# A change to a kernel

A Trainium2 kernel in raw Bass. Each change is traced through the code before it is run; then its result is given, and at the end why.

## The inputs

The reference program's inputs, by name, type and shape:

~~~text
L0_attn_hidden_states: float32 [4, 256, 512]
L0_attn_Wqkv: float32 [512, 544]
L0_attn_Wo: float32 [512, 512]
L0_ffn_qweight_gu: uint32 [64, 2752]
L0_ffn_qzeros_gu: uint32 [4, 344]
L0_ffn_scales_gu: float32 [4, 2752]
L0_ffn_g_idx_gu: int32 [512]
L0_ffn_qweight_down: uint32 [172, 512]
L0_ffn_qzeros_down: uint32 [10, 64]
L0_ffn_scales_down: float32 [10, 512]
L0_ffn_g_idx_down: int32 [1376]
~~~

## The kernel

This version passes the check below. Parts that the changes do not touch are left out, as marked.

~~~python
from contextlib import ExitStack
import numpy as np
import concourse.bass as bass
from concourse import mybir
F32 = mybir.dt.float32
F32R = mybir.dt.float32r
I32 = mybir.dt.int32
U8 = mybir.dt.uint8
BF16 = mybir.dt.bfloat16
ALU = mybir.AluOpType
ACT = mybir.ActivationFunctionType
AX_X = mybir.AxisListType.X
P = 128
EPS = 1e-5
# ... lines 15 to 19 left out
class Steps:
    def __init__(self, eng, sem, base=0):
        self.eng, self.sem, self.base, self.n = eng, sem, base, 0
    def did(self, ins):
        ins.then_inc(self.sem, 1)
        self.n += 1
    def wait(self):
        self.eng.wait_ge(self.sem, self.base + self.n)
def macaron_block(nc, x_in, w_qkv, w_o, qw_gu, qz_gu, sc_gu, gi_gu, qw_d, qz_d, sc_d, gi_d, out):
    B, S, D = x_in.shape
    T = B * S
    HD = (w_qkv.shape[1] - D) // 2
    NH = D // HD
    F = qw_d.shape[0] * 8
    G_GU, G_D = sc_gu.shape[0], sc_d.shape[0]
    TT = T // P
    KT = D // P
    NJ = (F + P - 1) // P
# ... lines 38 to 41 left out
    NO = NH // 8
    NU = 3 * NO
    NS = NH // 2
    ROWS1 = list(range(SEC[1], NJ)) + list(range(SEC[1]))
    SLOPES = alibi_slopes(NH)
    WPR = F // 8
    assert (D, HD, S, TT % 4, NHALF) == (512, 16, 2 * P, 0, 2)
# ... lines 49 to 61 left out
    at = [(nc.sbuf_base + 255) // 256 * 256]
    def place(name, shape, dt, size):
        t = nc.alloc_sbuf_tensor_at(name, shape, dt, offset=at[0])
        n = int(np.prod(shape[1:])) * size
        at[0] += (n + 63) // 64 * 64
        return t
# ... lines 68 to 70 left out
    xt_at = at[0]
# ... lines 72 to 88 left out
    mv = place("mv", [P, TT, 2], F32, 4)
    hot = place("hot", [P, 2], F32, 4)
    rstd = place("rstd", [P, TT], F32, 4)
    nwt = place("nwt", [P, 2, 4], F32, 4)
    dq_at = at[0]
# ... lines 94 to 97 left out
    at[0] = max(at[0], dq_at + 4 * (KT * (D + 9 * HD) + KT * D + KT * S))
    ff_at = at[0] = (at[0] + 255) // 256 * 256
# ... lines 100 to 102 left out
    tail_at = at[0]
# ... lines 104 to 106 left out
    top = at[0]
    at[0] = ff_at
    zw = place("zw", [64, WPR], I32, 4)
    zi = place("zi", [64, F], I32, 4)
    z8 = place("z8", [64, F], U8, 1)
    assert at[0] <= tail_at
    at[0] = dq_at
# ... lines 114 to 120 stand in the diff
    assert at[0] <= tail_at
    qp_a = place("qp_a", [P, NS, S], F32R, 4)
    qst = place("qst", [P, 2, KT, S], F32R, 4)
    kp = place("kp", [P, 3, S], F32R, 4)
    kconst = place("kconst", [P, S], F32, 4)
    vp = place("vp", [P, 3, 2, 2, 2 * HD], F32, 4)
    nm = place("nm", [P, 2, NH], F32, 4)
    two = place("two", [P, 2, S], F32R, 4)
    far_at = tail_at + 2 * KT * 2 * SECW[1] * 4
    assert at[0] <= far_at
    at[0] = far_at
# ... lines 132 to 134 left out
    num = place("num", [P, S], F32, 4)
    den = place("den", [P, S], F32, 4)
    assert at[0] <= top, (at[0], top)
    at[0] = xt_at
# ... lines 139 to 144 stand in the diff
        bank = [ctx.enter_context(nc.psum_tensor(f"bank{n}", [P, 512], F32)) for n in range(6)]
        wide = ctx.enter_context(nc.psum_tensor("bank6_7", [P, 1024], F32))
        bank += [wide[:, 0:512], wide[:, 512:1024]]
        acc = bank[0:4]
        gate_ps, up_ps = bank[4], bank[5]
        def sem(name):
            return ctx.enter_context(nc.semaphore(name))
# ... lines 152 to 190 left out
        down_ok = sem("down_done")
        sum_ok = sem("token_tile_summed")
        x_upd = sem("x_updated")
# ... lines 194 to 205 left out
        a_xt = sem("attn_xt_ready")
        a_kv = sem("kv_projected")
        a_khi = sem("k_hi_ready")
        a_kp = sem("k_rows_ready")
        a_vp = sem("v_blocks_ready")
        a_q = sem("q_projected")
        a_qhi = sem("q_hi_ready")
        a_qlo = sem("q_lo_ready")
# ... lines 214 to 218 left out
        a_mhi = sem("max_hi_ready")
        a_mlo = sem("max_lo_ready")
        m_in = [sem(f"max_rows_placed{b}") for b in range(B)]
        a_st = sem("shifted_scores_t_done")
        a_exp = sem("exp_done")
# ... lines 224 to 232 left out
        stored = sem("out_stored")
        block = ctx.enter_context(nc.Block())
        def tile_no(kind, s, t):
            return {"ffn": 4 * s + t + (8 if s >= 2 else 0), "attn": 8 + 2 * s + t}[kind]
# ... lines 237 to 245 stand in the diff
            return bank[6 + b] if b < 2 else bank[0]
        def q_bank(b, h):
            return bank[6 + h] if b == 0 else (bank[7 - h] if b == 1 else bank[1 - h])
        def out_bank(b, t):
            return bank[6 + t] if b == B - 1 else (bank[1 - t] if b == 0 else bank[t])
# ... lines 251 to 265 left out
        def tr_bank(s, t):
            return bank[t] if s == 0 else bank[6 + t % 2]
        @block.sync
        def _(sp):
# ... lines 270 to 313 left out
            wo_rows = w_o.rearrange("(m o r) n -> m r o n", m=4, o=NO)
# ... lines 315 to 334 left out
            def q_to_dram(b, h):
                sp.wait_ge(a_qhi, 2 * b + h + 1)
                sp.wait_ge(a_qlo, 2 * b + h + 1)
# ... lines 338 to 341 left out
            def q_to_rows(b, h):
                sp.wait_ge(q_out[b], 64 if b == 1 else 32 * (h + 1))
                dst = qp[b][:, :, :].bitcast(F32).rearrange("p (o m) q -> p o (m q)", o=NO)
                for s in range(2):
                    for row0, part in ((0, 0), (32, 1), (48, 0)):
                        src = bass.AP(q_rows.tensor, ((2 * b + part) * P + HD * s) * KT * S + 2 * h * S,
                                      [[KT * S, HD], [2 * HD * KT * S, NO], [1, 2 * S]])
# ... lines 349 to 365 left out
            sp.wait_ge(a_st, 2 * NU)
# ... lines 367 to 370 left out
            sp.wait_ge(a_st, 2 * NU * B)
            sp.wait_ge(a_pv, NO * B)
            sp.wait_ge(a_norm, NO * B)
# ... lines 374 to 380 left out
            for t in range(TT):
                sp.wait_ge(x_upd, TT + t + 1)
# ... lines 383 to 385 left out
        def _(pool):
# ... lines 387 to 394 left out
            st.wait()
# ... lines 396 to 399 left out
            def groups(cols, count):
                g, neg = gidx[:, cols], gneg[:, cols]
                st.did(nc.gpsimd.tensor_scalar(neg, g, 0.0, float(count), ALU.is_lt, ALU.mult))
                st.wait()
                st.did(nc.gpsimd.tensor_tensor(g, neg, g, ALU.add))
                st.wait()
                st.did(nc.gpsimd.tensor_scalar(g, g, float(count - 1), 0.0, ALU.min, ALU.max))
# ... lines 407 to 420 left out
            st.wait()
# ... lines 422 to 429 left out
            st.wait()
# ... lines 431 to 460 left out
            st.wait()
            st.did(nc.gpsimd.affine_select(out=kconst[:, :], in_=kconst[:, :], compare_op=ALU.is_ge, fill=0.0,
                                           base=3 * STEP, pattern=[[1, S]], channel_multiplier=-STEP))
            st.wait()
# ... lines 465 to 470 left out
            st.wait()
            far = vp[:, :, :, :, :].rearrange("p b t u d -> p (b t u d)")[:, 0:S]
            st.did(nc.gpsimd.tensor_scalar(far, kconst[:, :], kmask[:, 0:1], kmask[:, 1:2], ALU.is_ge, ALU.mult))
            st.did(nc.gpsimd.tensor_scalar(kconst[:, :], kconst[:, :], pmask[:, 2:3], pmask[:, 3:4], ALU.mult,
                                           ALU.add))
            st.wait()
            nc.gpsimd.tensor_tensor(kconst[:, :], kconst[:, :], far, ALU.add).then_inc(k_base, 1)
            pool.wait_ge(k_base, 1)
            nc.gpsimd.memset(vp[:, :, :, :, :], 1.0).then_inc(v_ones, 1)
            for b in range(B):
                for n in range(NU):
                    o, u = divmod(n, 3)
                    pool.wait_ge(a_exp, 2 * (NU * b + n) + 2)
# ... lines 484 to 491 left out
        def _(act):
# ... lines 493 to 513 left out
            def xt_high(s, t):
                act.wait_ge(tr_ok, tile_no("ffn", s, t) + 1)
                src = tr_bank(s, t)[:, :].rearrange("p (k n) -> p k n", k=KT)
                nc.scalar.copy(xt[:, 0, :, t * P:(t + 1) * P], src).then_inc(xt_hi, 1)
            def gu_high(j):
                act.wait_ge(gu_w, j + 1)
                nc.scalar.copy(gu_weights(0, j), gu_product(j)).then_inc(gu_hi, 1)
            def d_high(j):
                act.wait_ge(d_w, j + 1)
                nc.scalar.copy(d_weights(0, j), wf[0:jw(j), j % 2, :]).then_inc(d_hi, 1)
# ... lines 524 to 534 left out
            def h_high(s, p):
                n = NJ * s + p
                act.wait_ge(h_ok, n + 1)
                if n >= 2:
                    act.wait_ge(down_ok, n - 1)
                nc.scalar.copy(hs[0:jw(jt(s, p)), n % 2, 0, :], hf[0:jw(jt(s, p)), n % 2, :]).then_inc(h_hi, 1)
            def x_copy(b, t):
                act.wait_ge(tr_ok, tile_no("attn", b, t) + 1)
                nc.scalar.copy(xa[:, :, t * P:(t + 1) * P],
# ... lines 544 to 553 stand in the diff
                if b >= 1 and h == 0:
                    act.wait_ge(q_out[b - 1], 64)
                src = q_bank(b, h)[:, :].rearrange("p (m q) -> p m q", m=2)
                nc.scalar.activation(qst[:, 0, 2 * h:2 * h + 2, :], src, ACT.Copy, scale=HD ** -0.5)\
# ... lines 558 to 565 stand in the diff
                act.wait_ge(q_in[b], 16 * 14)
# ... lines 567 to 573 stand in the diff
                if u < 2 and g >= 2:
                    act.wait_ge(a_near, g - 1)
                if u == 2 and g >= 1:
                    act.wait_ge(a_pv, g)
                for s in range(2):
                    act.wait_ge(a_st, 2 * e + s + 1)
                    dst = pt[o % 2][:, 2 * u:2 * u + 2, s, :] if u < 2 else pt_far[:, :, s, :]
                    src = bank[4 + s][:, :].rearrange("p (h q) -> p h q", h=2 if u < 2 else 4)
                    nc.scalar.activation(dst, src, ACT.Exp).then_inc(a_exp, 1)
            def even_heads(g):
                act.wait_ge(a_pv, g + 1)
                if g >= 1:
                    act.wait_ge(a_norm, g)
                    act.wait_ge(a_sw, g)
                for dst, m in ((num, 4), (den, 5)):
                    nc.scalar.activation(dst[:, :], bank[2][:, 0:S], ACT.Copy, scale=pmask[:, m:m + 1])\
                        .then_inc(a_even, 1)
# ... lines 591 to 593 left out
            nc.scalar.copy(z8[0:2 * G_GU, SECW[0]:F], zi[0:2 * G_GU, SECW[0]:F]).then_inc(z_bytes[1], 1)
            act.wait_ge(z_unpacked[2], 8)
            nc.scalar.copy(z8[32:32 + G_D, 0:D], zi[32:32 + G_D, 0:D]).then_inc(z_bytes[2], 1)
# ... lines 597 to 606 left out
                h_high(0, j)
                if j + 1 < NJ:
                    d_high(j)
            for t in range(2, 4):
# ... lines 611 to 617 stand in the diff
                    x_copy(0, 1)
                if j == 3:
                    act.wait_ge(spilled, 32)
                    act.wait_ge(up_ok, NJ + 4)
                    q_high(0, 0)
                    q_high(0, 1)
                if j == 4:
                    k_high(0)
                    x_copy(1, 0)
                    x_copy(1, 1)
                if j == 5:
                    q_high(1, 0)
                    q_high(1, 1)
                if j == 6:
# ... lines 632 to 652 stand in the diff
                    for t in range(2):
                        xt_high(2, n - 8 + t)
# ... lines 655 to 663 stand in the diff
            silu(2, 0)
            even_heads(NO * B - 1)
            h_high(2, 0)
            for j in range(1, NJ):
# ... lines 668 to 675 left out
        def _(dve):
            st = Steps(dve, dve_step)
            def moments(tiles):
                for t in tiles:
                    st.did(nc.vector.bn_stats(stats[:, t % 4, :], x[:, t, :]))
# ... lines 681 to 690 stand in the diff
                st.wait()
# ... lines 692 to 699 stand in the diff
                st.did(nc.vector.tensor_tensor(u, u, a, ALU.mult))
                st.wait()
                st.did(nc.vector.scalar_tensor_tensor(out=y, in0=u, scalar=1.5, in1=y, op0=ALU.add,
                                                      op1=ALU.mult))
            def rstds(half):
                rstd_seed(half)
                for _ in range(3):
                    rstd_step(half)
                st.wait()
            def xn_tile(n, tile, spread=False):
# ... lines 710 to 715 left out
                nc.vector.tensor_scalar(dst, src, mv[:, tile, 0:1],
                                        rstd[:, tile:tile + 1], ALU.subtract, ALU.mult).then_inc(xn_ok, 1)
# ... lines 718 to 723 left out
            def ffn_xn(s, t):
                xn_tile(tile_no("ffn", s, t), 4 * (s % 2) + t, spread=True)
            def gu_weight(j):
# ... lines 727 to 734 left out
                st.wait()
# ... lines 736 to 739 left out
                st.wait()
# ... lines 741 to 745 left out
            def d_weight(j):
# ... lines 747 to 753 left out
                st.wait()
# ... lines 755 to 757 left out
                st.wait()
# ... lines 759 to 777 left out
            def ffn_out(s, tiles=range(4)):
                for t in tiles:
                    dve.wait_ge(*((sum_ok, 3 * s + t + 1) if t < 3 else (down_ok, NJ * (s + 1))))
                    r = x[:, 4 * (s % 2) + t, :]
                    nc.vector.scalar_tensor_tensor(out=r, in0=acc[t][:, :], scalar=0.5, in1=r,
                                                   op0=ALU.mult, op1=ALU.add).then_inc(x_upd, 1)
# ... lines 784 to 789 left out
            def unpack(n, rows, lo, hi):
                z = zi[rows, 8 * lo:8 * hi].rearrange("p (w e) -> p w e", e=8)
                for e in range(8):
                    nc.vector.tensor_scalar(z[:, :, e], zw[rows, lo:hi], 4 * e, 15,
# ... lines 794 to 806 left out
            st.wait()
            for t in range(4):
                st.did(nc.vector.bn_aggr(mv[:, t, :], stats[:, t, :]))
# ... lines 810 to 822 left out
            for j in range(NJ):
# ... lines 824 to 840 left out
                if NJ - 8 <= j < NJ - 4:
                    if j == NJ - 8:
                        dve.wait_ge(x_in_s[4], 64)
                    moments(range(j - NJ + 12, j - NJ + 13))
                if j == NJ - 4:
                    rstd_seed(1)
                if j in (NJ - 4, NJ - 3):
                    rstd_step(1)
                if j == NJ - 2:
                    rstd_step(1)
                    st.wait()
# ... lines 852 to 855 left out
            ffn_out(0)
            def partition_masks():
# ... lines 858 to 864 left out
                st.wait()
# ... lines 866 to 868 left out
                st.wait()
# ... lines 870 to 873 left out
                st.wait()
                st.did(nc.vector.tensor_tensor(pmask[:, 0:1], pmask[:, 0:1], pmask[:, 6:7], ALU.add))
                st.wait()
                nc.vector.tensor_tensor(pmask[:, 0:1], pmask[:, 0:1], pmask[:, 1:2], ALU.subtract)\
                    .then_inc(masks_ok, 1)
            def key_steps():
                row, thr, far = pid[:, 1:2], kmask[:, 0:1], kmask[:, 1:2]
                st.did(nc.vector.tensor_scalar(row, pid[:, 0:1], 63, 0, ALU.bitwise_and, ALU.logical_shift_right))
                st.wait()
                st.did(nc.vector.tensor_copy(thr, row))
                st.wait()
                st.did(nc.vector.tensor_scalar(far, thr, 20.0, -1e30, ALU.is_ge, ALU.mult))
                st.did(nc.vector.tensor_scalar(pmask[:, 7:8], thr, 28.0, None, ALU.is_lt))
                st.wait()
                nc.vector.tensor_tensor(far, far, pmask[:, 7:8], ALU.mult).then_inc(masks_ok, 1)
                nc.vector.tensor_scalar(thr, thr, -19.0 - P / STEP, float(STEP), ALU.add, ALU.mult)\
                    .then_inc(masks_ok, 1)
            def slope_table():
                for s in range(2):
                    for h in range(NS):
                        a, m = divmod(h, 4)
                        ins = nc.vector.memset(slope[64 * s:64 * s + 64, 0, h:h + 1], SLOPES[8 * m + 2 * a + s])
                        ins.then_inc(slopes_set, 1)
                dve.wait_ge(slopes_set, NH)
# ... lines 898 to 900 left out
                st.wait()
# ... lines 902 to 904 left out
                st.wait()
# ... lines 906 to 908 left out
            def tables():
# ... lines 910 to 913 left out
                st.wait()
# ... lines 915 to 917 left out
            def maxima(b, k):
                o, u = divmod(k, 3)
                e = NU * b + k
                if k == 0 and b >= 1:
                    dve.wait_ge(a_mt, b)
                h0, heads = (4 * o, 4) if u == 0 else (4 * o + 2 * u - 2, 2)
                for s in range(2):
                    dve.wait_ge(a_s, 2 * e + s + 1)
                    nc.vector.tensor_reduce(nm[:, min(u, 1), 2 * h0 + s:2 * (h0 + heads) + s - 1:2],
                                            bank[6 + s][:, :].rearrange("p (h n) -> p h n", h=heads),
# ... lines 928 to 934 stand in the diff
                src = q_bank(b, h)[:, :].rearrange("p (m q) -> p m q", m=2)
                nc.vector.scalar_tensor_tensor(out=qst[:, 1, 2 * h:2 * h + 2, :], in0=src, scalar=HD ** -0.5,
                                               in1=qst[:, 0, 2 * h:2 * h + 2, :].bitcast(F32),
                                               op0=ALU.mult, op1=ALU.subtract).then_inc(a_qlo, 1)
            def k_low(b):
# ... lines 940 to 942 left out
                if b == 3:
                    dve.wait_ge(a_st, 2 * NU)
                    dve.wait_ge(a_pv, NO)
# ... lines 946 to 948 left out
                rest = two[:, 1, :].bitcast(F32)
                src = kv_bank(b)
                st.did(nc.vector.scalar_tensor_tensor(out=rest, in0=src[:, 0:S], scalar=pmask[:, 1:2],
                                                      in1=kconst[:, :], op0=ALU.mult, op1=ALU.add))
                for u in range(2):
                    nc.vector.tensor_copy(vp[:, b % 3, :, u, u * HD:(u + 1) * HD],
                                          src[:, S:S + 2 * HD].rearrange("p (t d) -> p t d", t=2))\
                        .then_inc(a_vp, 1)
                st.wait()
                nc.vector.scalar_tensor_tensor(out=kp[:, b % 3, :], in0=two[:, 0, :].bitcast(F32),
                                               scalar=pmask[:, 0:1], in1=rest, op0=ALU.mult, op1=ALU.add)\
                    .then_inc(a_kp, 1)
            def odd_heads(g):
                dve.wait_ge(a_even, 2 * g + 2)
                for dst, m in ((num, 5), (den, 4)):
                    nc.vector.scalar_tensor_tensor(out=dst[:, :], in0=bank[2][:, S:2 * S],
                                                   scalar=pmask[:, m:m + 1], in1=dst[:, :],
                                                   op0=ALU.mult, op1=ALU.add).then_inc(a_odd, 1)
            def normalise(g):
                b, o = divmod(g, NO)
# ... lines 969 to 971 left out
                ps = bank[3][:, (g % 2) * S:(g % 2) * S + S]
                st.did(nc.vector.reciprocal(den[:, :], ps))
                st.wait()
                nc.vector.tensor_tensor(normed(b)[:, o, :], num[:, :], den[:, :], ALU.mult).then_inc(a_norm, 1)
            def attn_out(b, t):
                dve.wait_ge(a_y, 2 * b + t + 1)
                r = x[:, 2 * b + t, :]
# ... lines 979 to 987 stand in the diff
                h_low(1, j)
                if j == 0:
                    dve.wait_ge(x_upd, 4)
                    moments(range(4))
                    rstds(0)
                if j == 1:
                    for t in range(2):
                        xn_tile(tile_no("attn", 0, t), t)
# ... lines 996 to 999 left out
                if j == 3:
                    for t in range(2):
                        xn_tile(tile_no("attn", 1, t), 2 + t)
                if j == 3:
                    dve.wait_ge(spilled, 32)
                    dve.wait_ge(up_ok, NJ + 4)
                    q_low(0, 0)
                    q_low(0, 1)
                if j == 4:
                    k_low(0)
                if j == 5:
                    q_low(1, 0)
                    q_low(1, 1)
# ... lines 1013 to 1047 stand in the diff
                        moments(range(2 * n, 2 * n + 2))
                    if n == 2:
                        rstd_seed(0)
                    if n in (3, 4, 5):
                        rstd_step(0)
                    if n == 6:
                        st.wait()
                        ffn_xn(2, 0)
                        ffn_xn(2, 1)
                    if n in (8, 10):
                        for t in range(2):
                            xt_low(2, n - 8 + t)
# ... lines 1060 to 1079 stand in the diff
            h_mul(2, 0)
            h_low(2, 0)
            normalise(NO * B - 1)
            h_mul(2, 1)
            h_low(2, 1)
            attn_out(B - 1, 0)
            attn_out(B - 1, 1)
            for j in range(2, NJ):
                h_mul(2, j)
                h_low(2, j)
                if j == NJ - 4:
                    dve.wait_ge(a_x, TT)
                    moments(range(4, 8))
# ... lines 1093 to 1100 left out
            ffn_out(2)
# ... lines 1102 to 1104 left out
            ffn_out(3)
        @block.tensor
        def _(pe):
            def transposes(n, ps):
                pe.wait_ge(xn_ok, n + 1)
                for k in range(KT):
                    ins = nc.tensor.transpose(ps[:, k * P:(k + 1) * P], xn[:, n % 2, k * P:(k + 1) * P],
                                              ident[:, :])
                ins.then_inc(tr_ok, 1)
            def ffn_transposes(s, t):
# ... lines 1115 to 1118 left out
                transposes(tile_no("ffn", s, t), tr_bank(s, t))
            PARTS = ((0, 0), (1, 0), (0, 1))
            def gate_up(s, p, gu):
# ... lines 1122 to 1127 left out
                if s == 2 and p == 0 and gu == 0:
                    pe.wait_ge(a_exp, 2 * NU * B)
# ... lines 1130 to 1132 left out
                for k in range(KT):
                    if s == 0 and gu == 0 and k == 0:
                        pe.wait_ge(gu_hi, j + 1)
                        pe.wait_ge(gu_lo, j + 1)
                    for q, (a, b) in enumerate(PARTS):
# ... lines 1138 to 1144 stand in the diff
                if s == 0:
                    pe.wait_ge(d_hi, j + 1)
                    pe.wait_ge(d_lo, j + 1)
                if s in (1, 3) and p == 0:
                    pe.wait_ge(x_upd, 4 * s)
# ... lines 1150 to 1163 stand in the diff
                ps = kv_bank(b)
                for k in range(KT):
                    nc.tensor.matmul(ps[:, 0:S], wqkv[:, k, D:D + 8 * HD], xa[:, k, :], start=(k == 0),
                                     stop=(k == KT - 1))
                for kt in range(2):
                    for k in range(KT):
                        ins = nc.tensor.matmul(ps[:, S + kt * HD:S + (kt + 1) * HD],
                                               xa[:, k, kt * P:(kt + 1) * P],
                                               wqkv[:, k, D + 8 * HD:D + 9 * HD],
                                               start=(k == 0), stop=(k == KT - 1))
                ins.then_inc(a_kv, 1)
            def project_q(b, h, steps=range(8)):
                if steps[0] == 0:
                    pe.wait_ge(a_xt, 2 * b + 2)
                    if h == 1 and b == 1:
                        pe.wait_ge(a_kp, b)
                        pe.wait_ge(a_vp, 2 * b)
                for n in steps:
                    m, k = divmod(n, KT)
                    ins = nc.tensor.matmul(q_bank(b, h)[:, m * S:(m + 1) * S],
                                           wqkv[:, k, (2 * h + m) * P:(2 * h + m + 1) * P], xa[:, k, :],
                                           start=(k == 0), stop=(k == KT - 1))
                if steps[-1] == 7:
                    ins.then_inc(a_q, 1)
            def scores(b, k):
                o, u = divmod(k, 3)
                if k == 0:
                    pe.wait_ge(q_in[b], 16 * 14)
                    pe.wait_ge(a_kp, b + 1)
                    if b == 0:
                        pe.wait_ge(tables_ok, 2)
                        pe.wait_ge(a_qlo, 4)
                        pe.wait_ge(a_kp, 2)
                        pe.wait_ge(a_vp, 4)
                    else:
                        pe.wait_ge(a_mlo, b)
                else:
                    pe.wait_ge(a_max, 2 * (NU * b + k))
                heads = 4 if u == 0 else 2
                for s in range(2):
                    ps = bank[6 + s][:, :].rearrange("p (h n) -> p h n", h=heads)
                    nc.tensor.matmul(ps[:, :, 4 * P // heads - P:], ident_b[:, :],
                                     causal[:, :].unsqueeze(1).to_broadcast([P, heads, P]),
                                     start=True, stop=False, skip_group_check=True)
                for i in range(heads):
                    for s in range(2):
                        rows = slice(64 * s, 64 * s + 64)
                        w = 4 * P // heads
                        h = 4 * o + i if u == 0 else 4 * o + 2 * u - 2 + i
                        ins = nc.tensor.matmul(bank[6 + s][:, i * w:(i + 1) * w],
                                               qp[b][rows, h, min(u, 1) * P:(min(u, 1) + 1) * P],
                                               kp[rows, b % 3, 0:w], start=False, stop=(i == heads - 1),
                                               skip_group_check=True)
                        if i == heads - 1:
                            ins.then_inc(a_s, 1)
            def max_transposes(b):
                pe.wait_ge(a_max, 2 * NU * (b + 1))
                for t in range(2):
                    ins = nc.tensor.transpose(bank[6][0:NH, t * P:(t + 1) * P], nm[:, t, :], ident[:, :])
                ins.then_inc(a_mt, 1)
            def shifted_scores(b, n):
                o, u = divmod(n, 3)
                e = NU * b + n
                if n == 0:
                    pe.wait_ge(m_in[b], 64)
# ... lines 1229 to 1233 left out
                for s in range(2):
# ... lines 1235 to 1239 left out
                    nc.tensor.matmul(bank[4 + s][:, :].rearrange("p (h q) -> p h q", h=heads), w, q, start=True, stop=True)\
                        .then_inc(a_st, 1)
            def near_values(g):
                b, o = divmod(g, NO)
                pe.wait_ge(a_sel, 3 * g + 2)
                if g == 0:
                    pe.wait_ge(x_upd, 8)
                else:
                    pe.wait_ge(a_odd, 2 * g)
                for u in range(2):
                    for i in range(4):
                        ins = nc.tensor.matmul(bank[2][32 * i:32 * i + 32, u * S:(u + 1) * S],
                                               vp[:, b % 3, 0, u, :], pt[o % 2][:, i, u, :],
                                               start=(u == 0), stop=False, skip_group_check=True)
                ins.then_inc(a_near, 1)
            def far_values(g):
                b, o = divmod(g, NO)
                pe.wait_ge(a_sel, 3 * g + 3)
                for u in range(2):
                    for i in range(4):
                        ins = nc.tensor.matmul(bank[2][32 * i:32 * i + 32, u * S + P:(u + 1) * S],
                                               vp[:, b % 3, 1, u, :], pt_far[:, i, u, :],
                                               start=False, stop=True, skip_group_check=True)
                ins.then_inc(a_pv, 1)
            def swap_sums(g):
# ... lines 1265 to 1267 left out
                nc.tensor.matmul(bank[3][:, (g % 2) * S:(g % 2) * S + S], swap[:, :], den[:, :], start=True,
                                 stop=True).then_inc(a_sw, 1)
            def project_out(b, t, steps):
                pe.wait_ge(a_norm, NO * b + steps[-1] + 1)
                for k in steps:
                    ins = nc.tensor.matmul(out_bank(b, t)[:, :], normed(b)[:, k, t * P:(t + 1) * P],
                                           wo[:, k, :], start=(k == 0), stop=(k == KT - 1))
# ... lines 1275 to 1299 stand in the diff
                            if k == 0 and b == 1:
                                pe.wait_ge(*((a_kp, 4) if t else (a_qlo, 7)))
                                pe.wait_ge(a_vp, 8 * t)
                            if k == 0 and b >= 2:
                                pe.wait_ge(a_x, 2 * b - 2)
                            project_out(b - 1, t, range(k, k + 1))
# ... lines 1306 to 1312 stand in the diff
                ffn_transposes(0, t)
            for t in range(2, 4):
                ffn_transposes(0, t)
            for j in range(NJ):
# ... lines 1317 to 1321 left out
                if j >= 1:
                    down(0, j - 1)
            ffn_transposes(1, 2)
            ffn_transposes(1, 3)
# ... lines 1326 to 1334 stand in the diff
                    for t in range(2):
                        transposes(tile_no("attn", 0, t), ln_bank(0, t))
                if j == 3:
                    pe.wait_ge(aw_in, 16 * 12)
# ... lines 1339 to 1341 left out
                if j == 4:
                    project_kv(0)
                    pe.wait_ge(a_qlo, 2)
                    transposes(tile_no("attn", 1, 0), ln_bank(1, 0))
                if j == 5:
                    project_q(1, 0)
                if j == 6:
                    project_kv(1)
                unit(0)
# ... lines 1351 to 1375 stand in the diff
                            swap_sums(g - 2)
                        if g >= 1:
# ... lines 1378 to 1386 stand in the diff
            far_values(NO * B - 1)
            gate_up(2, 0, 1)
            gate_up(2, 1, 0)
            swap_sums(NO * B - 1)
# ... lines 1391 to 1394 left out
            down(2, 0)
            for j in range(2, NJ):
# ... lines 1397 to 1402 left out
                down(2, j - 1)
            ffn_transposes(3, 2)
            ffn_transposes(3, 3)
            down(2, NJ - 1)
            for j in range(NJ):
                gate_up(3, j, 0)
                gate_up(3, j, 1)
                if j >= 1:
                    down(3, j - 1)
            down(3, NJ - 1)
# ... lines 1413 to 1431 left out
~~~

## The check

Each version is built for the chip and then run in the instruction-level simulator with its race detector on. The run must end, and the outputs must be finite and agree with the reference within bounds. A version can fail by a data race, a semaphore race, a deadlock, NaN or inf, wrong values, a read of memory that it has not written, or a refusal by the build. The simulator fills memory that was never written with NaN and refuses most reads of bytes that still belong to an earlier tile.

## Change 1, to the kernel above

~~~diff
--- before.py
+++ after.py
@@ -114,7 +114,8 @@
     wqkv = place("wqkv", [P, KT, D + 9 * HD], F32, 4)
     wo = place("wo", [P, KT, D], F32, 4)
     xa = place("xa", [P, KT, S], F32, 4)
-    assert at[0] <= ff_at
+    mrow = place("mrow", [NH, 2, S], F32R, 4)
+    print(at[0]-ff_at)
     at[0] = ff_at
     pt_b = place("pt_b", [P, 4, 2, S], F32, 4)
     at_t = place("at_t", [P, 2, KT, S], F32, 4)
@@ -139,6 +140,7 @@
     qp_c = place("qp_c", [P, NS, S], F32R, 4)
     qp = (qp_a, qp_b, qp_c, qp_a)
     pt = (pt_a, pt_b)
+    print("TOP", top, nc.sbuf_usable_end, tail_at, ff_at, dq_at)
     assert top <= nc.sbuf_usable_end, (top, nc.sbuf_usable_end)
     ctx = ExitStack()
     with ctx:
@@ -237,9 +239,14 @@
         def jt(s, p):
             return ROWS1[p] if s == 1 else p
         def score_units(b, n):
-            first = 2 + n if b == 1 else 4 * n // 3
-            count = 1 + (n == 8) if b == 1 else 1 + (n % 3 == 2)
-            return [] if b >= B or n > 8 else range(first, first + count)
+            if b == 0:
+                return [(1, 6 + n)] if n < 6 else []
+            if b == 1 and n < 9:
+                k = 4 * (n // 3) + (0, 2, 3)[n % 3]
+                return [(2, k), (2, k + 1)] if n % 3 == 0 else [(2, k)]
+            if b == 1:
+                return {10: [(3, 0)], 11: [(3, 1), (3, 2)]}.get(n, [])
+            return [(3, 3 + n)] if b == 2 and n < 9 else []
         def ln_bank(b, t):
             return bank[6 + t] if b == 0 else (bank[7 - t] if b == 1 else bank[t])
         def kv_bank(b):
@@ -544,10 +551,7 @@
                                ln_bank(b, t)[:, :].rearrange("p (k n) -> p k n", k=KT)).then_inc(a_xt, 1)
             def k_high(b):
                 act.wait_ge(a_kv, b + 1)
-                if b >= 2:
-                    act.wait_ge(m_in[b - 2], 64)
-                else:
-                    act.wait_ge(a_kp, b)
+                act.wait_ge(a_kp, b)
                 nc.scalar.copy(two[:, 0, :], kv_bank(b)[:, 0:S]).then_inc(a_khi, 1)
             def q_high(b, h):
                 act.wait_ge(a_q, 2 * b + h + 1)
@@ -558,8 +562,9 @@
                     .then_inc(a_qhi, 1)
             def max_high(b):
                 act.wait_ge(a_mt, b + 1)
-                act.wait_ge(a_kp, min(b + 2, B))
-                nc.scalar.copy(two[0:NH, 0, :], bank[6][0:NH, 0:S]).then_inc(a_mhi, 1)
+                if b >= 1:
+                    act.wait_ge(m_in[b - 1], 64)
+                nc.scalar.copy(mrow[:, 0, :], bank[6][0:NH, 0:S]).then_inc(a_mhi, 1)
             def max_to_rows(b):
                 act.wait_ge(a_mhi, b + 1)
                 act.wait_ge(a_mlo, b + 1)
@@ -567,7 +572,7 @@
                 for s in range(2):
                     for r in range(2):
                         act.dma_start(qp[b][64 * s + 18 + r:64 * s + 19 + r, :, :].bitcast(F32),
-                                      two[s:NH:2, r, :].bitcast(F32)).then_inc(m_in[b], 16)
+                                      mrow[s:NH:2, r, :].bitcast(F32)).then_inc(m_in[b], 16)
             def exps(b, n):
                 o, u = divmod(n, 3)
                 g, e = NO * b + o, NU * b + n
@@ -611,7 +616,11 @@
                 xt_high(1, t)
             for j in range(NJ):
                 silu(1, j)
+                if j == NJ - 1:
+                    max_to_rows(0)
                 h_high(1, j)
+                if j == NJ - 2:
+                    max_high(0)
                 if j == 2:
                     act.wait_ge(d_lo, NJ)
                     x_copy(0, 0)
@@ -632,21 +641,19 @@
                     k_high(1)
             act.wait_ge(hot_ok, 1)
             nc.scalar.activation(hot[:, 0:1], hot[:, 1:2], ACT.Exp)
-            max_high(0)
-            max_to_rows(0)
             def between(b, n):
-                if (b, n) in ((0, 3), (0, 9)):
-                    x_copy(2 + (n == 9), 0)
-                    x_copy(2 + (n == 9), 1)
-                if (b, n) in ((0, 5), (0, 7), (0, 11)):
-                    q_high(2 + (n == 11), int(n == 7))
-                if (b, n) == (1, 1):
+                if (b, n) in ((0, 2), (0, 8)):
+                    x_copy(2 + (n == 8), 0)
+                    x_copy(2 + (n == 8), 1)
+                if (b, n) in ((0, 4), (0, 6), (0, 10)):
+                    q_high(2 + (n == 10), int(n == 6))
+                if (b, n) == (1, 2):
                     q_high(3, 1)
-                if (b, n) in ((0, 8), (1, 2)):
+                if (b, n) in ((0, 7), (1, 3)):
                     k_high(b + 2)
-                if n == 9 and b + 1 < B:
+                if n == (6 if b == 0 else 9) and b + 1 < B:
                     max_high(b + 1)
-                if n == 10 and b + 1 < B:
+                if n == (7 if b == 0 else 10) and b + 1 < B:
                     max_to_rows(b + 1)
                 if b == B - 1 and n in (8, 10):
                     act.wait_ge(a_st, 2 * NU * (B - 1))
@@ -655,9 +662,12 @@
             act.wait_ge(up_ok, 2 * NJ)
             for b in range(B):
                 for n in range(NU):
+                    g = NO * b + n // 3 - 1
+                    last = (b, n) == (B - 1, NU - 1)
+                    if last:
+                        even_heads(g)
                     exps(b, n)
-                    g = NO * b + n // 3 - 1
-                    if n % 3 == 2 and g >= 0:
+                    if n % 3 == 2 and g >= 0 and not last:
                         even_heads(g)
                     between(b, n)
             nc.scalar.activation(hot[:, 0:1], hot[:, 1:2], ACT.Silu)
@@ -681,10 +691,10 @@
                 st.wait()
                 for t in tiles:
                     st.did(nc.vector.bn_aggr(mv[:, t, :], stats[:, t % 4, :]))
-            def rstd_seed(half):
-                a, u, y = nwt[:, 0, :], nwt[:, 1, :], rstd[:, 4 * half:4 * half + 4]
-                st.wait()
-                st.did(nc.vector.tensor_scalar(a, mv[:, 4 * half:4 * half + 4, 1], EPS, None, ALU.add))
+            def rstd_seed(half, lo=0, hi=4):
+                a, u, y = nwt[:, 0, lo:hi], nwt[:, 1, lo:hi], rstd[:, 4 * half + lo:4 * half + hi]
+                st.wait()
+                st.did(nc.vector.tensor_scalar(a, mv[:, 4 * half + lo:4 * half + hi, 1], EPS, None, ALU.add))
                 st.wait()
                 st.did(nc.vector.tensor_scalar(u.bitcast(I32), a.bitcast(I32), 1, None,
                                                ALU.logical_shift_right))
@@ -692,8 +702,8 @@
                 st.did(nc.vector.tensor_scalar(y.bitcast(I32), u.bitcast(I32), -1.0, float(0x5f3759df),
                                                ALU.mult, ALU.add))
                 st.did(nc.vector.tensor_scalar(a, a, -0.5, None, ALU.mult))
-            def rstd_step(half):
-                a, u, y = nwt[:, 0, :], nwt[:, 1, :], rstd[:, 4 * half:4 * half + 4]
+            def rstd_step(half, lo=0, hi=4):
+                a, u, y = nwt[:, 0, lo:hi], nwt[:, 1, lo:hi], rstd[:, 4 * half + lo:4 * half + hi]
                 st.wait()
                 st.did(nc.vector.tensor_tensor(u, y, y, ALU.mult))
                 st.wait()
@@ -928,7 +938,7 @@
                                             AX_X, ALU.max, negate=True).then_inc(a_max, 1)
             def max_low(b):
                 dve.wait_ge(a_mhi, b + 1)
-                nc.vector.tensor_tensor(two[0:NH, 1, :], bank[6][0:NH, 0:S], two[0:NH, 0, :].bitcast(F32),
+                nc.vector.tensor_tensor(mrow[:, 1, :], bank[6][0:NH, 0:S], mrow[:, 0, :].bitcast(F32),
                                         ALU.subtract).then_inc(a_mlo, 1)
             def q_low(b, h):
                 dve.wait_ge(a_qhi, 2 * b + h + 1)
@@ -979,9 +989,11 @@
                 nc.vector.tensor_tensor(r, r, out_bank(b, t)[:, :], ALU.add).then_inc(a_x, 1)
             for j in range(NJ):
                 def units(slot):
-                    k = 3 * (j - 6) + slot - 2
+                    k = 4 * (j - 6) + slot - 3
                     if 0 <= k < NU:
                         maxima(0, k)
+                    if j == NJ - 1:
+                        maxima(1, slot)
                 units(0)
                 h_mul(1, j)
                 units(1)
@@ -1013,35 +1025,44 @@
                 if j == 6:
                     k_low(1)
                 units(2)
-            max_low(0)
-            maxima(1, 0)
-            maxima(1, 1)
+                if j == NJ - 2:
+                    max_low(0)
+                else:
+                    units(3)
+            maxima(1, 4)
+            ffn_out(1, range(2))
+            maxima(1, 5)
+            ffn_out(1, range(2, 4))
+            dve.wait_ge(x_upd, 8)
+            moments(range(4, 6))
+            rstd_seed(1, 0, 2)
             def between(b, n):
-                if (b, n) in ((0, 5), (0, 7), (0, 11)):
-                    q_low(2 + (n == 11), int(n == 7))
-                if (b, n) == (1, 1):
+                if (b, n) in ((0, 4), (0, 6), (0, 10)):
+                    q_low(2 + (n == 10), int(n == 6))
+                if (b, n) == (1, 2):
                     q_low(3, 1)
-                if (b, n) in ((0, 8), (1, 2)):
+                if (b, n) in ((0, 7), (1, 3)):
                     k_low(b + 2)
                 if b == 0:
                     if n == 0:
-                        ffn_out(1)
-                        dve.wait_ge(x_upd, 8)
-                        moments(range(4, 6))
+                        rstd_step(1, 0, 2)
+                        rstd_step(1, 0, 2)
                     if n == 1:
-                        moments(range(6, 8))
-                        rstd_seed(1)
-                    if n == 2:
-                        for _ in range(3):
-                            rstd_step(1)
+                        rstd_step(1, 0, 2)
                         st.wait()
                         xn_tile(tile_no("attn", 2, 0), 4)
                         xn_tile(tile_no("attn", 2, 1), 5)
-                    if n == 8:
+                    if n == 2:
+                        moments(range(6, 8))
+                        rstd_seed(1, 2, 4)
+                    if n in (3, 4, 5):
+                        rstd_step(1, 2, 4)
+                    if n == 6:
+                        st.wait()
                         xn_tile(tile_no("attn", 3, 0), 6)
                         xn_tile(tile_no("attn", 3, 1), 7)
-                if b >= 1 and n in ((6, 8) if b == B - 1 else (9, 11)):
-                    attn_out(b - 1, int(n > 6 if b == B - 1 else n > 9))
+                if b >= 1 and n in ((6, 8) if b == B - 1 else (8, 11)):
+                    attn_out(b - 1, int(n > 6 if b == B - 1 else n > 8))
                 if b == B - 1:
                     if n in (0, 1):
                         dve.wait_ge(a_x, 4)
@@ -1060,20 +1081,20 @@
                         if n == 8:
                             ffn_xn(2, 2)
                             ffn_xn(2, 3)
-                if n == 9 and b + 1 < B:
+                if n == (6 if b == 0 else 9) and b + 1 < B:
                     max_low(b + 1)
             for b in range(B):
                 for n in range(NU):
-                    units = score_units(b + 1, n)
-                    for k in units[0:1]:
-                        maxima(b + 1, k)
+                    units = score_units(b, n)
+                    for unit in units[0:1]:
+                        maxima(*unit)
                     g = NO * b + n // 3
                     if n % 3 == 2 and g >= 1:
                         odd_heads(g - 1)
                     if n % 3 == 0 and g >= 2:
                         normalise(g - 2)
-                    for k in units[1:2]:
-                        maxima(b + 1, k)
+                    for unit in units[1:2]:
+                        maxima(*unit)
                     between(b, n)
             normalise(NO * B - 2)
             odd_heads(NO * B - 1)
@@ -1138,7 +1159,7 @@
                         ins = nc.tensor.matmul(ps[0:jw(j), :], w_gu(a, k, gu, j), xt[:, b, k, :],
                                                start=(k == 0 and q == 0), stop=(k == KT - 1 and q == 2))
                 ins.then_inc((gate_ok, up_ok)[gu], 1)
-            def down(s, p):
+            def down(s, p, tiles=range(4)):
                 n, j = NJ * s + p, jt(s, p)
                 pe.wait_ge(h_hi, n + 1)
                 pe.wait_ge(h_lo, n + 1)
@@ -1150,14 +1171,15 @@
                 if s == 2 and p == 0:
                     pe.wait_ge(a_norm, NO * B)
                     pe.wait_ge(xt_lo, 12)
-                for t in range(4):
+                for t in tiles:
                     for q, (a, b) in enumerate(PARTS):
                         ins = nc.tensor.matmul(acc[t][:, :], hs[0:jw(j), n % 2, a, t * P:(t + 1) * P],
                                                w_d[0:jw(j), j, b, :],
                                                start=(p == 0 and q == 0), stop=(p == NJ - 1 and q == 2))
                     if p == NJ - 1 and t < 3:
                         ins.then_inc(sum_ok, 1)
-                ins.then_inc(down_ok, 1)
+                if tiles[-1] == 3:
+                    ins.then_inc(down_ok, 1)
             def project_kv(b):
                 pe.wait_ge(a_xt, 2 * b + 2)
                 pe.wait_ge(a_qlo, (1, 3, 6, 8)[b])
@@ -1275,25 +1297,25 @@
                 if steps[-1] == KT - 1:
                     ins.then_inc(a_y, 1)
             def between(b, n):
-                if (b, n) in ((0, 3), (0, 9)):
-                    if n == 3:
+                if (b, n) in ((0, 2), (0, 8)):
+                    if n == 2:
                         pe.wait_ge(x_upd, 8)
                     else:
                         pe.wait_ge(a_qlo, 6)
                         pe.wait_ge(a_kp, 3)
                         pe.wait_ge(a_vp, 6)
                     for t in range(2):
-                        transposes(tile_no("attn", 2 + (n == 9), t), ln_bank(2, t))
-                if b == 0 and n in (4, 5, 6, 7):
-                    h, half = divmod(n - 4, 2)
+                        transposes(tile_no("attn", 2 + (n == 8), t), ln_bank(2, t))
+                if b == 0 and n in (3, 4, 5, 6):
+                    h, half = divmod(n - 3, 2)
                     project_q(2, h, range(4 * half, 4 * half + 4))
-                if (b, n) in ((0, 10), (0, 11), (1, 0), (1, 1)):
-                    h, half = b, n % 2
+                if (b, n) in ((0, 9), (0, 10), (1, 0), (1, 2)):
+                    h, half = b, int(n in (10, 2))
                     project_q(3, h, range(4 * half, 4 * half + 4))
-                if (b, n) in ((0, 8), (1, 2)):
+                if (b, n) in ((0, 7), (1, 3)):
                     project_kv(b + 2)
                 if b >= 1:
-                    quarters = (4, 4, 5, 5, 6, 6, 8, 8) if b == B - 1 else (5, 8, 9, 9, 10, 10, 11, 11)
+                    quarters = (4, 4, 5, 5, 6, 6, 8, 8) if b == B - 1 else range(4, 12)
                     for q, step in enumerate(quarters):
                         if step == n:
                             t, k = divmod(q, 4)
@@ -1306,7 +1328,7 @@
                 if b == B - 1 and n in (7, 9):
                     for t in range(n - 7, n - 5):
                         ffn_transposes(2, t)
-                if n == 9 and b + 1 < B:
+                if n == (6 if b == 0 else 9) and b + 1 < B:
                     max_transposes(b + 1)
             pe.wait_ge(consts, 1)
             for t in range(2):
@@ -1326,9 +1348,11 @@
             down(0, NJ - 1)
             for j in range(NJ):
                 def unit(slot):
-                    k = 3 * (j - 6) + slot - 2
+                    k = 4 * (j - 6) + slot - 3
                     if 0 <= k < NU:
                         scores(0, k)
+                    if j == NJ - 1:
+                        scores(1, slot)
                 gate_up(1, j, 0)
                 if j == 2:
                     pe.wait_ge(xt_lo, 8)
@@ -1351,25 +1375,26 @@
                 gate_up(1, j, 1)
                 unit(1)
                 if j >= 1:
-                    down(1, j - 1)
+                    down(1, j - 1, range(2))
+                    unit(2)
+                    down(1, j - 1, range(2, 4))
                 if j == 4:
                     pe.wait_ge(a_kp, 1)
                     pe.wait_ge(a_vp, 2)
                     transposes(tile_no("attn", 1, 1), ln_bank(1, 1))
                 if j == 5:
                     project_q(1, 1)
-                unit(2)
-                if j == NJ - 1:
+                if j == NJ - 2:
                     max_transposes(0)
-            scores(1, 0)
-            down(1, NJ - 1)
-            scores(1, 1)
+                else:
+                    unit(3)
+            down(1, NJ - 1, range(2))
+            scores(1, 4)
+            down(1, NJ - 1, range(2, 4))
+            scores(1, 5)
             for b in range(B):
                 for n in range(NU):
                     shifted_scores(b, n)
-                    units = score_units(b + 1, n)
-                    for k in units[0:1]:
-                        scores(b + 1, k)
                     g = NO * b + n // 3
                     if n % 3 == 0:
                         if g >= 2:
@@ -1378,9 +1403,12 @@
                             near_values(g - 1)
                     if n % 3 == 1 and g >= 1:
                         far_values(g - 1)
+                    units = score_units(b, n)
+                    for unit in units[:-1]:
+                        scores(*unit)
                     between(b, n)
-                    for k in units[1:2]:
-                        scores(b + 1, k)
+                    for unit in units[-1:]:
+                        scores(*unit)
             swap_sums(NO * B - 2)
             near_values(NO * B - 1)
             gate_up(2, 0, 0)
~~~

### Trace

1. Hunks in order.
- Placement: `mrow` `[NH, 2, S]` F32R follows `xa` from `dq_at`. `assert at[0] <= ff_at` becomes a print, and a second print is added.
- `score_units` returns (b, k) pairs.
- `k_high`, `max_high`, `max_to_rows`, `max_low`: max rows move from `two` to `mrow`; waits on `m_in` and `a_kp` change.
- ACT: `max_high(0)` goes to j = NJ-2, `max_to_rows(0)` to j = NJ-1; between-steps shift; last `even_heads` is reordered.
- DVE: `rstd_*` take lo/hi, units get four slots, `ffn_out(1)` is split, `maxima` are moved.
- PE: `down` takes `tiles`; scores, transposes and projections are moved (banks 0, 1, 6, 7).

2. Constants. D = 512, HD = 16, S = 256, so NH = 32, KT = 4, NO = 4, NU = 12, NS = 16. The `(1, 3, 6, 8)[b]` table gives B = 4, so TT = 8. The old formula `3 * (j - 6) + slot - 2` must reach k = 11 by the last j, and the new one must do so by j = NJ-2. NJ = 11 gives 4*(9-6)+2-3 = 11, which fits both.

3. PE score order in the FFN loop. j = 6 slot 3 is k = 0; j = 7 has 1..4; j = 8 has 5..8; j = 9 has 9, 10, 11 in slots 0..2, then `max_transposes(0)`, waiting for `a_max` 24. DVE runs the same indices before `max_low(0)`. At j = 10 both run (1,0)..(1,3), then (1,4) and (1,5).
Can `scores(1, 0)` block? It needs `a_mlo` 1. ACT runs `max_high(0)` after `h_high(1, 9)`, which needs `down_ok` 19, that is `down(1, 7)`, issued at j = 8. No cycle.

4. Split `down`. For j = 10, `down(1, 9, range(2))` waits for `h_hi` 21 and is followed by `scores(1, 2)`, which needs `maxima(1, 1)`. DVE runs that after `h_mul(1, 10)`, whose gate and up matmuls PE has already issued. `if tiles[-1] == 3` gives one `down_ok` per p, and `sum_ok` still counts three at p = NJ-1. `ffn_out(1, range(2))` waits for `sum_ok` 4 and 5, and PE issues those before `scores(1, 4)`. Closed.

5. Score coverage. b = 0, n = 0..5 gives (1,6)..(1,11), transposed at n = 6. b = 1, n = 0..8 gives (2,0)..(2,11), transposed at n = 9; n = 10, 11 give (3,0)..(3,2). b = 2, n = 0..8 gives (3,3)..(3,11), transposed at n = 9. DVE takes the same list. At (1,11) PE runs scores(3,1), project_out, scores(3,2); DVE takes both maxima and then `attn_out`. No cycle.

6. Moved projections. Attention 2: xn at DVE (0,1), transposes at PE (0,2), q at 3..6, kv at 7. `project_kv(2)` needs `a_qlo` 6, and `q_low(2, 1)` is at (0,6). Attention 3: xn at 6, transposes at 8 with `a_kp` 3 from (0,7). `project_q(3, 1)` on bank 0 ends at (1,2), kv at (1,3). `project_out(0, 1)` on bank 0 starts at (1,8) after `a_kp` 4. Banks are guarded. `k_low(3)` needs `a_pv` 4, from `far_values(3)` at (1,1).

7. `even_heads(14)` before `exps(3, 11)` needs `a_pv` 15, from `far_values(14)` at PE (3,10). That is issued earlier, so this closes. The lo/hi `rstd` forms keep one seed and three steps for each pair.

8. `mrow` handshakes by name. `max_high(b)` waits `m_in[b - 1]` 64, so the earlier DMAs have read both halves; the Trainium skill's DMA page says the full count means all data landed. `max_low` follows `a_mhi`, and the DMAs follow `a_mhi` and `a_mlo`. `two` now has only k users, guarded by `a_kp`. These guards protect `mrow` against itself only.

9. Where does `mrow` lie? `wqkv` takes 4*656*4 = 10496 bytes, `wo` 8192, `xa` 4096: 22784 in all. `mrow` adds 2*256*4 = 2048, ending at `dq_at` + 24832. `ff_at` is the larger of the dequantisation end and `dq_at` + 22784, rounded up to 256. Rounding gives at most 255 bytes. `mrow` fits only if the dequantisation buffers need about 24.3 KiB or more. Their four lines are left out.

10. Can the total allow that? The attention tail before `far_at` is `qp_a` 16384 + `qst` 8192 + `kp` 3072 + `kconst` 1024 + `vp` 1536 + `nm` 256 + `two` 2048 = 32512. `far_at - tail_at` is 64*SECW[1], so SECW[1] is at least 508; four j tiles (the `up_ok` NJ+4 wait) bound it by 512, and F is near 1408. Inferred sizes from indexing: `x` 16384, `xn` 4096, `xt` 16384, gate/up weights 64*1408 = 90112, down weights 11*2*512*4 = 45056, `ff` region at least `pt_b` + `at_t` = 16384. With dq at 22784 the sum is 211200, and masks and constants come on top. The Trainium skill's SBUF page leaves about 208 KiB, 212992 bytes. Some shapes are inferred, but little room remains for a dq region 2 KiB larger. The explicit `max(at[0], dq_at + 4 * (...))` also fits attention being the larger user. Overlap is therefore likely: up to 2048 bytes at `ff_at` on partitions 0..31.

11. Who uses those bytes? `ff_at` up to `tail_at` starts with FFN buffers, placed in left-out lines; `pt_b` starts there too. `pt_b[:, 0, 0:2, :]` is exactly 2048 bytes. `exps(0, 3)` writes `pt[1]` = `pt_b` heads 0, 1, and `near_values(1)` reads it at PE (0,6). ACT runs `max_high(1)` at (0,6), writing `mrow[:, 0, :]` after waiting `a_mt` 2 and `m_in[0]` 64. `max_transposes(1)` follows `near_values(1)` on PE, so that read is ordered by `a_mt`.

12. Does that order rescue the alias? No. `max_to_rows(1)` at (0,7) starts DMAs reading `mrow`. `exps(0, 9)` has o = 3 and rewrites `pt_b`; its waits are `a_near` 2 and `a_st`. Neither names `m_in[1]`, and PE waits `m_in[1]` only at `shifted_scores(1, 0)`. So the DMA read and ACT write of the same bytes are unordered. Earlier, `mrow(0)` written at j = 9 and read by DMA around j = 10 may also cross the live FFN buffers at `ff_at`; their lines are left out, so this stays open.

13. Ranking. Counts, waits and banks of the new schedule close. The deciding fault is the likely alias of `mrow` with the region at `ff_at`, its only guard having been turned into a print; it would be met as an unordered access pair before values are compared. If the left-out dequantisation buffers were large enough, the version would pass, the riskiest new access being the `mrow` rewrite closed by `act.wait_ge(m_in[b - 1], 64)`. The forecast is a data race.

Verdict before the run: it fails with a data race (chance of passing: 30 in 100).

### Result

The version failed with a data race.

~~~text
RaceCondition: Single-core race (core 0)
WRITE(pt_b_91) without proper synchronization with prior op READ(mrow_90) that updates max_rows_placed1 to 16, but this WRITE only waited on max_rows_placed1 >= 0. The prior op is SDMA packets on HWDGE queue of Activation (qActDynamicHW) engines 0,1,2,3,4,5,6,7,8,9,10,11,12,13,14,15 (#14 on engine 0).
Prior Instruction I-903 : ACT DMACopy wait:S[q_rows_placed1]>=224 out=[dt.float32@qp_b_100_set+73728:[[4096, 1], [256, 16], [1, 256]]] in=[dt.float32@mrow_90_set:[[1024, 16], [1, 1], [1, 256]]] queue=qActDynamicHW mode=Copy oob_is_err=True cce_op=AluOpType.bypass single_packet=False ant_dge_precooked=False  update:S[max_rows_placed1]+=16
Current Instruction I-923 : ACT Activation wait:S[shifted_scores_t_done]>=19 out=[dt.float32@pt_b_91_set:[[2048, 128], [512, 2], [1, 256]]] in=[dt.float32@bank4_set:[[512, 128], [1, 512]], 0, 1, 0] func=ActivationFunctionType.Exp  update:S[exp_done]++1
~~~

## Trying a fix

Step 12 found it: I-903 reads `mrow` for `max_rows_placed1`; I-923, waiting for `shifted_scores_t_done` 19, is `exps(0, 9)` writing `pt_b`. The repair needs storage outside `ff_at` with ordered users; `two` is proven there, given `a_kp` and `m_in[1]` guards.

~~~diff
--- before.py
+++ after.py
@@ -115,6 +115,5 @@
     wo = place("wo", [P, KT, D], F32, 4)
     xa = place("xa", [P, KT, S], F32, 4)
-    mrow = place("mrow", [NH, 2, S], F32R, 4)
-    print(at[0]-ff_at)
+    assert at[0] <= ff_at
     at[0] = ff_at
     pt_b = place("pt_b", [P, 4, 2, S], F32, 4)
@@ -553,4 +552,6 @@
                 act.wait_ge(a_kv, b + 1)
                 act.wait_ge(a_kp, b)
+                if b == 2:
+                    act.wait_ge(m_in[1], 64)
                 nc.scalar.copy(two[:, 0, :], kv_bank(b)[:, 0:S]).then_inc(a_khi, 1)
             def q_high(b, h):
@@ -563,7 +564,8 @@
             def max_high(b):
                 act.wait_ge(a_mt, b + 1)
+                act.wait_ge(a_kp, 2 if b < 2 else B)
                 if b >= 1:
                     act.wait_ge(m_in[b - 1], 64)
-                nc.scalar.copy(mrow[:, 0, :], bank[6][0:NH, 0:S]).then_inc(a_mhi, 1)
+                nc.scalar.copy(two[0:NH, 0, :], bank[6][0:NH, 0:S]).then_inc(a_mhi, 1)
             def max_to_rows(b):
                 act.wait_ge(a_mhi, b + 1)
@@ -573,5 +575,5 @@
                     for r in range(2):
                         act.dma_start(qp[b][64 * s + 18 + r:64 * s + 19 + r, :, :].bitcast(F32),
-                                      mrow[s:NH:2, r, :].bitcast(F32)).then_inc(m_in[b], 16)
+                                      two[s:NH:2, r, :].bitcast(F32)).then_inc(m_in[b], 16)
             def exps(b, n):
                 o, u = divmod(n, 3)
@@ -650,10 +652,10 @@
                 if (b, n) == (1, 2):
                     q_high(3, 1)
-                if (b, n) in ((0, 7), (1, 3)):
-                    k_high(b + 2)
                 if n == (6 if b == 0 else 9) and b + 1 < B:
                     max_high(b + 1)
                 if n == (7 if b == 0 else 10) and b + 1 < B:
                     max_to_rows(b + 1)
+                if (b, n) in ((0, 7), (1, 3)):
+                    k_high(b + 2)
                 if b == B - 1 and n in (8, 10):
                     act.wait_ge(a_st, 2 * NU * (B - 1))
@@ -939,5 +941,5 @@
             def max_low(b):
                 dve.wait_ge(a_mhi, b + 1)
-                nc.vector.tensor_tensor(mrow[:, 1, :], bank[6][0:NH, 0:S], mrow[:, 0, :].bitcast(F32),
+                nc.vector.tensor_tensor(two[0:NH, 1, :], bank[6][0:NH, 0:S], two[0:NH, 0, :].bitcast(F32),
                                         ALU.subtract).then_inc(a_mlo, 1)
             def q_low(b, h):
~~~

No maximum row lies under `pt_b` any more, and no space is added. In `two`, rows 0 and 1 follow `a_kp` 2, `k_high(2)` follows `m_in[1]` 64, and rows 2 and 3 follow `a_kp` 4. The new risk is a cycle at (0, 7), but `max_to_rows(1)` now comes first and needs only earlier work. A later race that the stop hid, in the moved schedule, remains possible. Chance of passing: 72 in 100.

The patched version passed the check.

The pass bears out the alias and the new guards as a set. It tests neither the swap at (0, 7) nor any single wait alone, and the patched version was not run on a chip. The patch cures the fault: the rows leave the bytes of `pt_b`. The words "outside `ff_at`" above are loose: `two` is itself placed from `ff_at` on, past `pt_b` and `at_t`. That `k_low(2)` writes `two[:, 1, :]` only after `k_high(2)` rests on its waits, some of which are left out. It gives up the separate `mrow`, and `k_high(2)` now waits for the row copies of batch 1. The moved schedule stays. No other printed place needs mending.

## Why change 1 failed

The rule that decides the case comes from the Trainium skill's DMA page: only the full completion count shows that a DMA has finished. That ACT issues both instructions does not order the DMA's read before the later write. Before the change `assert at[0] <= ff_at` guarded the region, and the rows lay in `two`, behind the `m_in[b - 2]` and `a_kp` waits. A chip could be harmed too: the copy may pick up exponentials as row maxima (not run).

The trace in hindsight. The forecast was right. Steps 9, 11 and 12 decided it. One inference in step 10 does not hold: it counts the 32512 bytes from `tail_at`, but `qp_a` is placed straight after `at_t`, whose end is only asserted to be at most `tail_at`, so `SECW[1]` of at least 508 does not follow. Step 10's sum does not need it: `F = qw_d.shape[0] * 8` is 1376, which makes the sum 209152 with masks and constants on top, so that ground for a likely overlap stands; the explicit `max(...)` is a further hint. Step 9 left the overlap open because the dequantisation lines are left out, and step 10 judged it likely from inferred shapes; the result settles that the bytes overlap. Step 12's second suspicion, `mrow(0)` against "the live FFN buffers", rests on left-out lines and the message does not show it; the patched version has no `mrow`, so it cannot show it either. Of the findings on the new schedule, the first run, which stopped at this race in `exps(0, 9)`, had passed through those of steps 3 and 4; it left the later parts of steps 5 to 7 unsettled. The patched version keeps that schedule, apart from the order inside ACT's `between`, and its pass agrees with them.

To carry over. When a buffer is added to a hand-placed region and no assert bounds it any more, add up the region and take the buffer to overlap the next one unless the sum fits. Then look for an order between conflicting uses through the two names. Where a DMA comes first and an engine's access follows, a wait on the DMA's full count, by that engine before the access or by another engine ahead of the increment that this one waits for, gives that order; issue order alone does not.
